# A change to a kernel

A Trainium2 kernel in Tile. Each change is traced through the code before it is run; then its result is given, and at the end why.

## The kernel

This version passes the check below. Parts that the changes do not touch are left out, as marked.

~~~python
from contextlib import ExitStack
import numpy as np
import concourse.bass as bass
import concourse.tile as tile
from concourse import mybir
from concourse.masks import make_identity
F32 = mybir.dt.float32
F32R = mybir.dt.float32r
BF = mybir.dt.bfloat16
AF = mybir.ActivationFunctionType
ALU = mybir.AluOpType
AX = mybir.AxisListType
PSUM = bass.MemoryType.PSUM
DRAM = bass.MemoryType.DRAM
T = 512
D = 128
NW = 6
WS = 96
HID = 341
CH = [(0, 128), (128, 128), (256, 85)]
BIG = 1.0e30
ISQ8 = 1.0 / float(np.sqrt(8.0))
SQ128 = float(np.sqrt(128.0))
def tables():
    f = np.float32
    half = np.arange(0, 64, 2, dtype=f)
    inv = f(1.0) / f(10000.0) ** (half / f(64))
    t = np.arange(T, dtype=f)
    fr = t[:, None] * inv[None, :]
    base = (half + f(0.4 * 64)) / f(1.4 * 64)
    power = (t - f(T // 2)) / f(32.0)
    sc = base[None, :] ** power[:, None]
    cos, sin = np.cos(fr), np.sin(fr)
    rot = np.stack(
        [
            np.concatenate([cos * sc, cos * sc], 1),
            np.concatenate([-sin * sc, sin * sc], 1),
            np.concatenate([cos / sc, cos / sc], 1),
            np.concatenate([-sin / sc, sin / sc], 1),
        ]
    ).astype(f)
    theta = f(10000.0) ** (-np.arange(0, 8, 2, dtype=f) / f(8))
    fr = t[:, None] * theta[None, :]
    rm = np.concatenate([np.cos(fr), np.sin(fr)], 1).astype(f)
    c, s = rm[:, ::2], rm[:, 1::2]
    rope = np.stack(
        [
            np.concatenate([c, s], 1),
            np.concatenate([-s, c], 1),
            np.concatenate([-c, -s], 1),
            np.concatenate([s, -c], 1),
        ]
    ).astype(f)
    tau = np.arange(64)[:, None]
    kap = np.arange(128)[None, :]
    ok = (kap >= tau) & (kap <= tau + 64)
    m = np.where(ok, 0.0, -BIG).astype(f)
    m0 = np.where(ok & (kap >= 64), 0.0, -BIG).astype(f)
    mask = np.zeros((128, 4, 128), f)
    for p in range(4):
        mask[:64, p] = m0 if p == 0 else m
        mask[64:, p] = m
    return rot, rope, mask.reshape(128, 512)
def bc_row(ap, parts):
    return ap.rearrange("(o d) -> o d", o=1).to_broadcast([parts, ap.shape[0]])
def body(ctx, tc, a):
    nc = tc.nc
    NB = a["x"].shape[0]
    V, S, G, PE = nc.vector, nc.scalar, nc.gpsimd, nc.tensor
    dma = nc.sync.dma_start
    bcp = NW * NB
    const = ctx.enter_context(tc.tile_pool(name="const", bufs=1))
    dram = ctx.enter_context(tc.tile_pool(name="dram", bufs=1, space=DRAM))
    psA = ExitStack()
    pools = [psA.enter_context(tc.tile_pool(name="psA", bufs=4, space=PSUM))]
    def pst(par, nm):
        return pools[0].tile([128, 512], F32, tag=f"ps{par}", name=nm)
    s0d = dram.tile([NB, T, D], F32, name="s0d")
    ident = const.tile([128, 128], F32, name="ident")
    make_identity(nc, ident)
    identb = const.tile([128, 128], BF, name="identb")
    V.tensor_copy(identb, ident)
    mhalf = const.tile([128, 16], F32, name="mhalf")
    G.memset(mhalf, -0.5)
    def layer_stats(pool, src, par, nm):
        st = pool.tile([128, 4, 6], F32, tag=f"st{par}", name=f"st{nm}")
        mv = pool.tile([128, 4, 2], F32, tag=f"mv{par}", name=f"mv{nm}")
        for p in range(4):
            V.bn_stats(st[:, p, :], src[:, p, :])
            V.bn_aggr(mv[:, p, :], st[:, p, :])
        ve = pool.tile([128, 4], F32, tag=f"ve{par}", name=f"ve{nm}")
        V.tensor_scalar(ve, mv[:, :, 1], 1e-5, None, ALU.add)
        rs = pool.tile([128, 4], F32, tag=f"rs{par}", name=f"rs{nm}")
        G.tensor_tensor(rs, ve, mhalf[:, 0:4], ALU.pow)
        return mv, rs
    def normalise(dst, src, mv, rs):
        for p in range(4):
            V.tensor_scalar(dst[:, p, :], src[:, p, :], mv[:, p, 0:1], rs[:, p : p + 1], ALU.subtract, ALU.mult)
    def transpose4(dst, src, par, nm, eng):
        pt = pst(par, nm)
        for p in range(4):
            PE.transpose(pt[:, p * 128 : p * 128 + 128], src(p), ident)
        eng(dst, pt)
    with ExitStack() as st:
        big = st.enter_context(tc.tile_pool(name="big", bufs=1))
        wk = st.enter_context(tc.tile_pool(name="wk", bufs=2))
        winT = big.tile([128, 256], F32, name="winT")
        dma(out=winT, in_=a["w_inT"])
        binb = big.tile([128, 256], F32, name="binb")
        dma(out=binb, in_=bc_row(a["b_in"], 128))
        bab = big.tile([bcp, 2, 128], F32, name="bab")
        dma(out=bab[:, 0, :], in_=bc_row(a["b_a"], bcp))
        dma(out=bab[:, 1, :], in_=bc_row(a["b_b"], bcp))
        woutT = big.tile([128, 2, 128], F32, name="woutT")
        dma(out=woutT, in_=a["w_outT"].rearrange("(k c) h -> c k h", k=2))
        V.tensor_scalar(woutT, woutT, 0.5, None, ALU.mult)
        boutb = big.tile([bcp, 128], F32, name="boutb")
        dma(out=boutb, in_=bc_row(a["b_out"], bcp))
        Z = big.tile([128, 256, WS], F32, name="Z")
        xnTs = []
        for i in range(2):
            t = big.tile([128, 32 + T + 64], F32, name=f"xnTp{i}")
            V.memset(t, 0.0)
            xnTs.append(t)
        for b in range(NB):
            par = b % 2
            xt = wk.tile([128, 4, 128], F32, tag="xA", name=f"xA{b}")
            dma(out=xt, in_=a["x"][b].rearrange("(n p) d -> p n d", p=128))
            mv, rs = layer_stats(wk, xt, 0, f"A{b}")
            xn = wk.tile([128, 4, 128], F32, tag="xnA", name=f"xnA{b}")
# ... lines 131 to 145 left out
        for g in range(26):
            c0 = 5 * g
            n = min(5, 128 - c0)
            tp = wk.tile([128, 2, 5, WS], F32, tag="toep", name=f"toep{g}", bufs=3)
            res = []
            for k, nm in enumerate(("wpad_a", "wpad_b")):
# ... lines 152 to 157 left out
                cv = wk.tile([bcp, 5, WS], F32, tag=f"cv{k}", name=f"cv{g}_{k}")
# ... lines 159 to 164 left out
                th = wk.tile([bcp, 5, WS], F32, tag=f"th{k}", name=f"th{g}_{k}")
# ... lines 166 to 172 left out
        for q in range(WS // 4):
            yt = wk.tile([128, 4, 2, bcp], F32, tag="yt", name=f"yt{q}")
# ... lines 175 to 185 left out
            so = wk.tile([bcp, 4, 128], F32, tag="so", name=f"so{q}")
# ... lines 187 to 191 left out
    wo = const.tile([128, 2, 4, 128], F32, name="wo")
    w1h = const.tile([128, 2, 2 * HID], F32R, name="w1h")
    w1l = const.tile([128, 2, 2 * HID], F32R, name="w1l")
    w2 = const.tile([128, 2, 3, 128], F32, name="w2")
    b1 = const.tile([128, 2, 2, 3], F32, name="b1")
    rot = const.tile([128, 2, 2, 4, 2, 64], F32, name="rot")
    maskb = const.tile([128, 512], BF, name="maskb")
    rope = const.tile([128, 4, 4, 8], F32, name="rope")
    wl1 = const.tile([128, 384], F32, name="wl1")
    bl1 = const.tile([128, 384], F32, name="bl1")
    wol1 = const.tile([128, 128], F32, name="wol1")
    bol1 = const.tile([128, 128], F32, name="bol1")
    wf1 = const.tile([128, 512], F32, name="wf1")
    wf2 = const.tile([128, 4, 128], F32, name="wf2")
    seh = const.tile([128, 512], F32R, name="seh")
    sel = const.tile([128, 512], F32R, name="sel")
    wqd = dram.tile([2, 4, 128, 2, 384], F32R, name="wqd")
    ones2 = const.tile([128, 128], F32R, name="ones2")
    with ExitStack() as st:
        sp = st.enter_context(tc.tile_pool(name="setup", bufs=1))
        onesf = sp.tile([128, 128], F32, name="onesf")
        V.memset(onesf, 1.0)
        V.tensor_copy(ones2, onesf)
        for l in range(2):
            wq = sp.tile([128, 1536], F32, name="wq", tag="wq")
            dma(out=wq, in_=a["wqkv"][l])
            wqh = sp.tile([128, 1536], F32R, name="wqh", tag="wqh")
            V.tensor_copy(wqh, wq)
            wql = sp.tile([128, 1536], F32R, name="wql", tag="wql")
# ... lines 221 to 224 left out
            w1 = sp.tile([128, 2 * HID], F32, name="w1", tag="w1")
# ... lines 226 to 231 left out
            lgb = sp.tile([128, 2], F32, name=f"lgb{l}")
# ... lines 233 to 242 left out
            qkb = sp.tile([128, 2, 64], F32, name=f"qkb{l}")
# ... lines 244 to 246 left out
            qks = sp.tile([128, 2, 64], F32, name=f"qks{l}")
            V.tensor_copy(qks[:, :, 0:32], qkb[:, :, 32:64])
            V.tensor_copy(qks[:, :, 32:64], qkb[:, :, 0:32])
            for i in range(4):
                rt = sp.tile([128, 4, 64], F32, name=f"rt{l}{i}", tag="rt", bufs=2)
# ... lines 252 to 254 left out
        mf = sp.tile([128, 512], F32, name="mf")
        dma(out=mf, in_=a["mask"])
# ... lines 257 to 259 left out
        for i, nm in enumerate("qkv"):
            dma(out=wl1[:, i * 128 : i * 128 + 128], in_=a[f"W{nm}T"])
            dma(out=bl1[:, i * 128 : i * 128 + 128], in_=bc_row(a[f"b{nm}"], 128))
        dma(out=wol1, in_=a["WoT"])
        dma(out=bol1, in_=bc_row(a["bo"], 128))
        dma(out=wf1, in_=a["wf1"])
        dma(out=wf2, in_=a["wf2"].rearrange("(j p) d -> p j d", p=128))
        gx = sp.tile([128, 2], F32, name="gx")
        dma(out=gx[:, 0:1], in_=a["gamma_x"].rearrange("(p o) -> p o", o=1))
        dma(out=gx[:, 1:2], in_=a["gamma_slot"].rearrange("(p o) -> p o", o=1))
        V.tensor_scalar(wf1, wf1, gx[:, 0:1], None, ALU.mult)
        gg = sp.tile([128, 1], F32, name="gg")
        V.tensor_tensor(gg, gx[:, 0:1], gx[:, 1:2], ALU.mult)
        se = sp.tile([128, 4, 128], F32, name="se")
        dma(out=se, in_=a["slots"].rearrange("(n p) d -> p n d", p=128))
        sq = sp.tile([128, 4, 128], F32, name="sesq")
        ss = sp.tile([128, 4], F32, name="sess")
# ... lines 277 to 279 left out
        sr = sp.tile([128, 4], F32, name="sesr")
# ... lines 281 to 284 left out
        seT = sp.tile([128, 512], F32, name="seT")
# ... lines 286 to 289 left out
    pools[0] = ctx.enter_context(tc.tile_pool(name="psB", bufs=2, space=PSUM))
    wk = ctx.enter_context(tc.tile_pool(name="wkB", bufs=2))
    pers = ctx.enter_context(tc.tile_pool(name="pers", bufs=1))
    Vt = pers.tile([128, 4, 17, 16], F32, name="Vt")
    G.memset(Vt, 1.0)
    scr = dram.tile([2, 2, 16, 4, 8, 512], F32R, name="scr")
    nbufs = {
        "s_0": 4, "s_1": 4, "s_a": 5, "s_b": 2, "q_0": 4, "q_1": 4,
        "B_0": 1, "B_1": 1, "h_0": 1, "h_1": 1, "hT_0": 1, "hT_1": 1, "wq_0": 1, "wq_1": 1,
        "rt_0": 1, "rt_1": 1, "kT_0": 1, "kT_1": 1, "qT_0": 1, "qT_1": 1, "vs_0": 1, "vs_1": 1,
        "xi_0": 3, "QS_a": 1, "KS_a": 1, "qk_a": 2, "xT_a": 1, "s1_a": 1, "x1_a": 1, "on_a": 1,
        "D_b": 1, "C_b": 1, "xr_b": 1, "xT_b": 1, "sl_b": 1,
    }
    ow = wk.tile([128, 512], F32, tag="s_a", name="ow", bufs=nbufs["s_a"])
    V.memset(ow, 1.0)
    for i in range(2):
        for k in range(2):
            dma(out=scr[i, k, :, 3].bitcast(F32), in_=ow)
    npsum = {"0": 2, "1": 2, "a": 3, "b": 1}
    cnt = [0]
    def mk(sid, b):
        def tl(shape, tag, dt=F32):
            cnt[0] += 1
            tg = f"{tag}_{sid}"
            return wk.tile(shape, dt, tag=tg, name=f"{tag}{sid}_{b}_{cnt[0]}", bufs=nbufs.get(tg, 2))
        def pt_(nm):
            cnt[0] += 1
            return pools[0].tile([128, 512], F32, tag=f"ps{sid}", name=f"{nm}{sid}_{b}_{cnt[0]}", bufs=npsum[sid])
        def quad(src, nm):
            pt = pt_(nm)
            for p in range(4):
                PE.transpose(pt[:, p * 128 : p * 128 + 128], src(p), ident)
            return pt
        def split(pt, tag):
            t = tl([128, 2, 512], tag, F32R)
            S.copy(t[:, 0, :], pt)
            V.tensor_tensor(t[:, 1, :], pt, t[:, 0, :].bitcast(F32), ALU.subtract)
            return t
        return tl, pt_, quad, split
    def mm3(out, lh, ll, rh, rl, start=True, stop=True):
        PE.matmul(out, lh, rh, start=start, stop=False)
        PE.matmul(out, lh, rl, start=False, stop=False)
        PE.matmul(out, ll, rh, start=False, stop=stop)
    def load_x(tl, b, tag):
        x = tl([128, 4, 128], tag)
        dma(out=x, in_=a["x"][b].rearrange("(n p) d -> p n d", p=128))
        return x
    def layer(b, l, xf):
        sid = str(l)
        tl, pt_, quad, split = mk(sid, b)
        def shift(src):
            h = tl([128, 4, 128], "h")
            dma(out=h[:, :, 0:64], in_=src[:, :, 0:64])
            dma(out=h[1:128, :, 64:128], in_=src[0:127, :, 64:128])
            dma(out=h[0:1, 1:4, 64:128], in_=src[127:128, 0:3, 64:128])
            G.memset(h[0:1, 0, 64:128], 0.0)
            return h
        h = shift(xf)
        hT = split(quad(lambda p: h[:, p, :], "hT"), "hT")
        oT = tl([128, 4, 512], "B")
        for c in range(4):
# ... lines 351 to 354 left out
            v = tl([128, 4, 128], "v")
            for p in range(4):
                pq = pt_("pq")
                cs = slice(p * 128, p * 128 + 128)
                mm3(pq[:, 0:384], hT[:, 0, cs], hT[:, 1, cs], wq[:, 0, :], wq[:, 1, :])
                S.copy(v[:, p, :], pq[:, 256:384])
                q3 = pq[:, 0:256].rearrange("t (g d) -> t g d", g=4)
                sq = tl([128, 4, 64], "q")
                S.activation(sq, q3, AF.Square)
                V.tensor_reduce(ss[:, p, :], sq, AX.X, ALU.add)
                t1 = tl([128, 2, 2, 64], "q")
# ... lines 366 to 374 left out
                G.tensor_tensor(
# ... lines 376 to 378 left out
            vs = tl([128, 4, 128], "vs")
            G.memset(vs[0:64, 0, :], 0.0)
            dma(out=vs[0:64, 1:4, :], in_=v[64:128, 0:3, :])
            dma(out=vs[64:128, :, :], in_=v[0:64, :, :])
            ssf = ss.rearrange("t p g -> t (p g)")
            V.tensor_scalar(ssf, ssf, 1e-24, None, ALU.max)
            y = tl([128, 4, 4], "y")
            G.tensor_tensor(y.rearrange("t p g -> t (p g)"), ssf, mhalf, ALU.pow)
            G.tensor_tensor(rt[:, :, 2:4, :], rt[:, :, 2:4, :], y[:, :, 2:4, None].to_broadcast([128, 4, 2, 64]), ALU.mult)
            qT = tl([128, 512], "qT")
            S.copy(qT, quad(lambda p: rt[:, p, 0:2, :].rearrange("t g d -> t (g d)"), "qT"))
            kT = tl([128, 512], "kT")
            S.copy(kT, quad(lambda p: rt[:, p, 2:4, :].rearrange("t g d -> t (g d)"), "kT"))
            o = tl([128, 4, 2, 64], "s")
            for hh in range(2):
                r0 = 64 * hh
                sc = pt_("sc")
                s4 = sc.rearrange("t (p k) -> t p k", p=4)
                PE.matmul(sc, identb, maskb, start=True, stop=False)
                for u in range(8):
# ... lines 399 to 406 left out
                m = tl([128, 4], "m")
                V.tensor_reduce(m, s4, AX.X, ALU.max)
                nb_ = tl([128, 4], "nb")
                V.scalar_tensor_tensor(nb_, m, -1.0, y[:, :, hh], ALU.mult, ALU.mult)
                pr = tl([128, 4, 128], "s")
                sums = tl([128, 4], "sums")
                for p in range(4):
                    S.activation(pr[:, p, :], s4[:, p, :], AF.Exp, bias=nb_[:, p : p + 1], scale=y[:, p, hh : hh + 1], accum_out=sums[:, p : p + 1])
                prT = tl([128, 512], "s")
                S.copy(prT, quad(lambda p: pr[:, p, :], "prT"))
                ri = tl([128, 4], "ri")
                V.reciprocal(ri, sums)
                po = pt_("po")
                for u in range(8):
                    q0 = 64 * (u % 2)
                    PE.matmul(
                        po[q0 : q0 + 64, (u // 2) * 64 : (u // 2) * 64 + 64],
                        prT[:, 64 * u : 64 * u + 64],
                        (v if u % 2 else vs)[:, u // 2, r0 : r0 + 64],
                        start=True, stop=True,
                    )
                V.tensor_tensor(
                    o[:, :, hh, :], po[:, 0:256].rearrange("t (p d) -> t p d", p=4),
                    ri[:, :, None].to_broadcast([128, 4, 64]), ALU.mult,
                )
            S.copy(oT[:, c, :], quad(lambda p: o[:, p].rearrange("t h d -> t (h d)"), "oT"))
        pw = pt_("pw")
        for p in range(4):
            for c in range(4):
                PE.matmul(pw[:, p * 128 : p * 128 + 128], oT[:, c, p * 128 : p * 128 + 128], wo[:, l, c, :], start=(c == 0), stop=(c == 3))
        V.tensor_tensor(xf, xf, pw.rearrange("t (p d) -> t p d", p=4), ALU.add)
        h = shift(xf)
        mv, rs = layer_stats(wk, h, f"_{sid}", f"C{b}{l}")
        normalise(h, h, mv, rs)
        hnT = split(quad(lambda p: h[:, p, :], "hnT"), "hT")
        hh = tl([128, 3, 512], "B")
        G.memset(hh[64:128, 2, :], 1.0)
        for j, (r, n) in enumerate(CH):
            pg = pt_("pg")
            cs = slice(HID + r, HID + r + n)
            mm3(pg[:n], w1h[:, l, cs], w1l[:, l, cs], hnT[:, 0, :], hnT[:, 1, :])
# ... lines 448 to 451 left out
            mm3(pa[:n], w1h[:, l, cs], w1l[:, l, cs], hnT[:, 0, :], hnT[:, 1, :])
            V.scalar_tensor_tensor(hh[:n, j, :], pa[:n], b1[:n, l, 0, j : j + 1], gl[:n], ALU.add, ALU.mult)
        pw = pt_("pw2")
        for p in range(4):
            for j, (r, n) in enumerate(CH):
                n1 = 86 if j == 2 else n
                PE.matmul(pw[:, p * 128 : p * 128 + 128], hh[:n1, j, p * 128 : p * 128 + 128], w2[:n1, l, j, :], start=(j == 0), stop=(j == 2))
        V.tensor_tensor(xf, xf, pw.rearrange("t (p d) -> t p d", p=4), ALU.add)
        return xf
    def first(b):
        tl = mk("0", b)[0]
        x = load_x(tl, b, "xi")
        mv, rs = layer_stats(wk, x, "_0", f"B{b}")
        normalise(x, x, mv, rs)
        return layer(b, 0, x)
    def second(b, g0):
        tl, pt_, quad, split = mk("a", b)
        x = load_x(tl, b, "s")
        s0 = tl([128, 4, 128], "s")
        dma(out=s0, in_=s0d[b].rearrange("(n p) d -> p n d", p=128))
        th = tl([128, 4, 128], "s")
        S.activation(th, g0, AF.Tanh, scale=0.5)
        V.scalar_tensor_tensor(th, th, 1.0, g0, ALU.add, ALU.mult)
        G.tensor_tensor(th, th, s0, ALU.mult)
        x1 = tl([128, 4, 128], "x1")
        V.scalar_tensor_tensor(x1, th, 0.5, x, ALU.mult, ALU.add)
        mv, rs = layer_stats(wk, x1, "_a", f"D{b}")
        xn1 = tl([128, 4, 128], "s")
# ... lines 480 to 487 left out
        xr = mk("b", b)[0]([128, 4, 129], "xr")
        G.memset(xr[:, :, 128:129], 1.0)
        for p in range(4):
            V.tensor_scalar(xr[:, p, 0:128], xn1[:, p, :], rr[:, p : p + 1], None, ALU.mult)
        xnT = tl([128, 512], "xT")
        S.copy(xnT, quad(lambda p: xn1[:, p, :], "xnT"))
        qk = [tl([128, 4, 128], "qk") for _ in range(2)]
        for p in range(4):
# ... lines 496 to 514 left out
        sc_ = scr[b % 2]
        QS = tl([128, 4, 512], "QS", F32R)
        KS = tl([128, 4, 512], "KS", F32R)
        for i in range(2):
# ... lines 519 to 523 left out
            for j, t in enumerate((hi, lo, hi) if i else (hi, hi, lo)):
                dma(out=sc_[i, :, j].bitcast(F32), in_=t.bitcast(F32))
            G.dma_start(out=(KS if i else QS), in_=sc_[i].rearrange("(G g) j r t -> (g j r) G t", G=4))
        mx = tl([128, 4, 4, 4], "mx")
        for G_ in range(4):
            for qt in range(4):
                for g in range(4):
                    sc = pt_("s1")
                    PE.matmul(sc, QS[32 * g : 32 * g + 24, G_, qt * 128 : qt * 128 + 128], KS[32 * g : 32 * g + 24, G_, :], start=True, stop=True)
                    V.tensor_reduce(mx[:, qt, G_, g : g + 1], sc, AX.X, ALU.max)
        pm = pt_("pm")
        for qt in range(4):
# ... lines 536 to 540 left out
        dma(out=sc_[0, :, 3, 0, :].bitcast(F32), in_=mh.bitcast(F32))
        dma(out=sc_[0, :, 3, 1, :].bitcast(F32), in_=ml.bitcast(F32))
        G.dma_start(out=QS, in_=sc_[0].rearrange("(G g) j r t -> (g j r) G t", G=4))
        on = tl([128, 4, 4, 4, 8], "on")
        for G_ in range(4):
            pv = pt_("pv")
            for kt in range(4):
                for g in range(4):
                    sc = pt_("s2")
                    PE.matmul(sc, KS[32 * g : 32 * g + 26, G_, kt * 128 : kt * 128 + 128], QS[32 * g : 32 * g + 26, G_, :], start=True, stop=True)
                    e = tl([128, 512], "s")
                    S.activation(e, sc, AF.Exp, scale=ISQ8)
                    PE.matmul(
                        pv[32 * g : 32 * g + 32, :], Vt[:, kt, 4 * G_ + g : 4 * G_ + g + 2, :].rearrange("t h r -> t (h r)"), e,
                        start=(kt == 0), stop=(kt == 3),
                    )
            ou = tl([128, 512], "s")
            S.copy(ou, pv)
            pu4 = quad(lambda p: ou[:, p * 128 : p * 128 + 128], "pu").rearrange("t (p g r) -> t p g r", p=4, g=4)
            ri = tl([128, 4, 4], "ri1")
            V.reciprocal(ri, pu4[:, :, :, 8])
            V.tensor_tensor(on[:, :, G_], pu4[:, :, :, 0:8], ri[:, :, :, None].to_broadcast([128, 4, 4, 8]), ALU.mult)
        o5 = on.rearrange("t p a g (i e) -> t p (a g) i e", e=2)
        t1 = tl([128, 4, 16, 2, 4], "s")
        t2 = tl([128, 4, 16, 2, 4], "s")
        for k_, t in ((0, t1), (1, t2)):
# ... lines 567 to 571 left out
        ao = tl([128, 4, 128], "s")
        G.tensor_tensor(ao.rearrange("t p c -> t (p c)"), t1.rearrange("t p h a i -> t (p h a i)"), t2.rearrange("t p h a i -> t (p h a i)"), ALU.add)
        aoT = tl([128, 512], "xT")
        S.copy(aoT, quad(lambda p: ao[:, p, :], "aoT"))
# ... lines 576 to 580 left out
        tl, pt_, quad, split = mk("b", b)
        xrT = split(quad(lambda p: xr[:, p, 0:128], "xrT"), "xT")
        mc = tl([128, 4], "mc")
        for st_ in range(4):
            pl = pt_("plT")
            cs = slice(st_ * 128, st_ * 128 + 128)
            mm3(pl, seh[:, cs], sel[:, cs], xrT[:, 0, :], xrT[:, 1, :])
            V.tensor_reduce(mc[:, st_ : st_ + 1], pl, AX.X, ALU.max)
        def neg_rows(m, nm):
            pm = pt_(nm)
            for k_ in range(4):
                PE.matmul(pm[0:1, k_ * 128 : k_ * 128 + 128], m[:, k_ : k_ + 1], ident, start=True, stop=True)
            rh = tl([1, 512], "s", F32R)
            S.activation(rh, pm[0:1], AF.Copy, scale=-1.0)
            rl = tl([1, 512], "s", F32R)
            V.scalar_tensor_tensor(rl, pm[0:1], -1.0, rh.bitcast(F32), ALU.mult, ALU.subtract)
            return rh, rl
        rh, rl = neg_rows(mc, "pmc")
        mr = tl([128, 4], "mr")
        Dx = tl([128, 4, 512], "D")
        for p in range(4):
            pl = pt_("pl")
            cs = slice(p * 128, p * 128 + 128)
            mm3(pl, xrT[:, 0, cs], xrT[:, 1, cs], seh, sel)
            V.tensor_reduce(mr[:, p : p + 1], pl, AX.X, ALU.max)
            PE.matmul(pl, ones2[0:1, :], rh, start=False, stop=False, skip_group_check=True)
            PE.matmul(pl, ones2[0:1, :], rl, start=False, stop=True, skip_group_check=True)
            S.activation(Dx[:, p, :], pl, AF.Exp)
        rh, rl = neg_rows(mr, "pmr")
        Cx = tl([128, 4, 512], "C")
        for st_ in range(4):
            pl = pt_("plT2")
            cs = slice(st_ * 128, st_ * 128 + 128)
            mm3(pl, seh[:, cs], sel[:, cs], xrT[:, 0, :], xrT[:, 1, :], stop=False)
            PE.matmul(pl, ones2[0:1, :], rh, start=False, stop=False)
            PE.matmul(pl, ones2[0:1, :], rl, start=False, stop=True)
            S.activation(Cx[:, st_, :], pl, AF.Exp)
        sl = tl([128, 4, 128], "sl")
        for s2 in range(2):
            psl = pt_("psl")
            for i in range(2):
                st_ = 2 * s2 + i
                for p in range(4):
                    PE.matmul(psl[:, i * 129 : i * 129 + 129], Dx[:, p, st_ * 128 : st_ * 128 + 128], xr[:, p, :], start=(p == 0), stop=(p == 3))
            rc = tl([128, 2], "rc")
            V.reciprocal(rc, psl[:, 0:258].rearrange("s (i d) -> s i d", i=2)[:, :, 128])
            for i in range(2):
                S.activation(sl[:, 2 * s2 + i, :], psl[:, i * 129 : i * 129 + 128], AF.Copy, scale=rc[:, i : i + 1])
        slT = tl([128, 512], "s")
        S.copy(slT, quad(lambda p: sl[:, p, :], "slT"))
        hf_ = tl([128, 4, 512], "D")
        for j in range(4):
            ph = pt_("ph")
            PE.matmul(ph, wf1[:, j * 128 : j * 128 + 128], slT, start=True, stop=True)
            S.activation(hf_[:, j, :], ph, AF.Gelu)
        prx = tl([128, 4, 129], "xr")
        G.memset(prx[:, :, 128:129], 1.0)
        pp = pt_("pp")
        for st_ in range(4):
            for j in range(4):
                PE.matmul(pp[:, st_ * 128 : st_ * 128 + 128], hf_[:, j, st_ * 128 : st_ * 128 + 128], wf2[:, j, :], start=(j == 0), stop=(j == 3))
        S.copy(prx[:, :, 0:128], pp.rearrange("s (a d) -> s a d", a=4))
        xo = tl([128, 4, 128], "sl")
        for s2 in range(2):
# ... lines 645 to 660 left out
        dma(out=a["out"][b].rearrange("(n p) d -> p n d", p=128), in_=xo)
    f, g = {}, {}
    for it in range(NB + 2):
        if 0 <= it - 2 < NB:
            second(it - 2, g.pop(it - 2))
        if 0 <= it - 1 < NB:
            g[it - 1] = layer(it - 1, 1, f.pop(it - 1))
        if it < NB:
            f[it] = first(it)
def arrays_of(inputs):
    g = lambda n: np.ascontiguousarray(np.asarray(inputs[n]))
    tr = lambda n: np.ascontiguousarray(np.asarray(inputs[n]).T)
    rot, rope, mask = tables()
    def wpad(n):
        w = np.asarray(inputs[n])
        return np.pad(w.reshape(w.shape[0], w.shape[2]), ((0, 0), (96, 96)))
    return {
        "x": g("L0_attn_x"),
        "w_inT": tr("L0_attn_w_in"),
        "b_in": g("L0_attn_b_in"),
        "wpad_a": wpad("L0_attn_w_a"),
        "b_a": g("L0_attn_b_a"),
        "wpad_b": wpad("L0_attn_w_b"),
        "b_b": g("L0_attn_b_b"),
        "w_outT": tr("L0_attn_w_out"),
        "b_out": g("L0_attn_b_out"),
        "wqkv": np.ascontiguousarray(g("L0_ffn_wqkv").reshape(2, 128, 3, 4, 128).transpose(0, 1, 3, 2, 4)).reshape(2, 128, 1536),
        "q_scale": g("L0_ffn_q_scale"),
        "k_scale": g("L0_ffn_k_scale"),
        "wo": g("L0_ffn_wo"),
        "ln_g": g("L0_ffn_ln_g"),
        "ln_b": g("L0_ffn_ln_b"),
        "w1": g("L0_ffn_w1"),
        "b1": g("L0_ffn_b1"),
        "w2": g("L0_ffn_w2"),
        "b2": g("L0_ffn_b2"),
        "WqT": tr("L1_attn_Wq"),
        "bq": g("L1_attn_bq"),
        "WkT": tr("L1_attn_Wk"),
        "bk": g("L1_attn_bk"),
        "WvT": tr("L1_attn_Wv"),
        "bv": g("L1_attn_bv"),
        "WoT": tr("L1_attn_Wo"),
        "bo": g("L1_attn_bo"),
        "gamma_x": g("L1_ffn_gamma_x"),
        "gamma_slot": g("L1_ffn_gamma_slot"),
        "slots": g("L1_ffn_slot_embeds").reshape(512, 128),
        "wf1": g("L1_ffn_w1"),
        "wf2": g("L1_ffn_w2"),
        "rot": rot,
        "rope": rope,
        "mask": mask,
    }
def program(arrays):
    import concourse.bacc as bacc
    nc = bacc.Bacc("TRN2", target_bir_lowering=False, num_devices=1)
    a = {}
    named = {}
    for k, v in arrays.items():
        named[f"in_{k}_dram"] = v
        a[k] = nc.dram_tensor(f"in_{k}_dram", v.shape, mybir.dt.from_np(v.dtype), kind="ExternalInput").ap()
    a["out"] = nc.dram_tensor("out_0_dram", arrays["x"].shape, F32, kind="ExternalOutput").ap()
    with tile.TileContext(nc) as tc, ExitStack() as ctx:
        body(ctx, tc, a)
    return nc, named
def kernel(**inputs):
    from concourse.bass_utils import run_bass_kernel_spmd
    nc, named = program(arrays_of(inputs))
    r = run_bass_kernel_spmd(nc, [named], core_ids=[0])
    return r.results[0]["out_0_dram"]
~~~

## The check

Each version is built for the chip and then run in the instruction-level simulator with its race detector on. The run must end, and the outputs must be finite and agree with the reference within bounds. A version can fail by a data race, a semaphore race, a deadlock, NaN or inf, wrong values, a read of memory that it has not written, or a refusal by the build. The simulator fills memory that was never written with NaN and refuses most reads of bytes that still belong to an earlier tile. Tile gives a tile its slot at its first write; tiles of one tag take their slots in the order in which the code first writes them, while other ready work may be reordered; a deadlock over slots is found when the kernel is built.

## Change 1, to the kernel above

~~~diff
--- before.py
+++ after.py
@@ -21,6 +21,11 @@
 BIG = 1.0e30
 ISQ8 = 1.0 / float(np.sqrt(8.0))
 SQ128 = float(np.sqrt(128.0))
+DBG = False
+LTOT = 96.0
+ATOT = 133.0
+MTOT = 33.0
+PLAN = [("L0", 0.0, 0.98), ("L0b", 1.03, 0.98), ("L1", 2.06, 0.98), ("M", 2.16, 0.8)]
 def tables():
     f = np.float32
     half = np.arange(0, 64, 2, dtype=f)
@@ -287,36 +292,34 @@
         V.tensor_copy(seh, seT)
         V.tensor_tensor(sel, seT, seh.bitcast(F32), ALU.subtract)
     psA.close()
-    pools[0] = ctx.enter_context(tc.tile_pool(name="psB", bufs=2, space=PSUM))
+    pools[0] = ctx.enter_context(tc.tile_pool(name="psB", bufs=1, space=PSUM))
     wk = ctx.enter_context(tc.tile_pool(name="wkB", bufs=2))
     pers = ctx.enter_context(tc.tile_pool(name="pers", bufs=1))
     Vt = pers.tile([128, 4, 17, 16], F32, name="Vt")
     G.memset(Vt, 1.0)
     scr = dram.tile([2, 2, 16, 4, 8, 512], F32R, name="scr")
     nbufs = {
-        "s_0": 4, "s_1": 4, "s_a": 5, "s_b": 2, "q_0": 4, "q_1": 4,
-        "B_0": 1, "B_1": 1, "h_0": 1, "h_1": 1, "hT_0": 1, "hT_1": 1, "wq_0": 1, "wq_1": 1,
-        "rt_0": 1, "rt_1": 1, "kT_0": 1, "kT_1": 1, "qT_0": 1, "qT_1": 1, "vs_0": 1, "vs_1": 1,
-        "xi_0": 3, "QS_a": 1, "KS_a": 1, "qk_a": 2, "xT_a": 1, "s1_a": 1, "x1_a": 1, "on_a": 1,
-        "D_b": 1, "C_b": 1, "xr_b": 1, "xT_b": 1, "sl_b": 1,
+        "s0": 5, "q0": 4, "B0": 2, "h0": 2, "hT0": 2, "wq0": 2, "rt0": 2, "kT0": 4, "qT0": 4, "vs0": 4, "v0": 4, "y0": 5, "xi0": 3,
+        "sa": 5, "QSa": 1, "KSa": 1, "qka": 2, "xTa": 1, "s1a": 1, "x1a": 1, "ona": 1,
+        "sb": 2, "Db": 1, "Cb": 1, "xrb": 1, "xTb": 1, "slb": 1,
     }
-    ow = wk.tile([128, 512], F32, tag="s_a", name="ow", bufs=nbufs["s_a"])
+    npsum = {"pq": 1, "sc": 2, "tr": 2, "s": 2, "pv": 1}
+    ow = wk.tile([128, 512], F32, tag="sa", name="ow", bufs=nbufs["sa"])
     V.memset(ow, 1.0)
     for i in range(2):
         for k in range(2):
             dma(out=scr[i, k, :, 3].bitcast(F32), in_=ow)
-    npsum = {"0": 2, "1": 2, "a": 3, "b": 1}
     cnt = [0]
-    def mk(sid, b):
+    def mk(sid, b, dflt):
         def tl(shape, tag, dt=F32):
             cnt[0] += 1
-            tg = f"{tag}_{sid}"
+            tg = f"{tag}{sid}"
             return wk.tile(shape, dt, tag=tg, name=f"{tag}{sid}_{b}_{cnt[0]}", bufs=nbufs.get(tg, 2))
-        def pt_(nm):
+        def pt_(nm, tag=dflt):
             cnt[0] += 1
-            return pools[0].tile([128, 512], F32, tag=f"ps{sid}", name=f"{nm}{sid}_{b}_{cnt[0]}", bufs=npsum[sid])
-        def quad(src, nm):
-            pt = pt_(nm)
+            return pools[0].tile([128, 512], F32, tag=tag, name=f"{nm}{sid}_{b}_{cnt[0]}", bufs=npsum[tag])
+        def quad(src, nm, tag=dflt):
+            pt = pt_(nm, tag)
             for p in range(4):
                 PE.transpose(pt[:, p * 128 : p * 128 + 128], src(p), ident)
             return pt
@@ -334,9 +337,14 @@
         x = tl([128, 4, 128], tag)
         dma(out=x, in_=a["x"][b].rearrange("(n p) d -> p n d", p=128))
         return x
-    def layer(b, l, xf):
-        sid = str(l)
-        tl, pt_, quad, split = mk(sid, b)
+    def layer(b, l, box):
+        tl, pt_, quad, split = mk("0", b, "tr")
+        if l == 0:
+            xf = load_x(tl, b, "xi")
+            mv, rs = layer_stats(wk, xf, "_0", f"B{b}")
+            normalise(xf, xf, mv, rs)
+            box[b] = xf
+        xf = box[b]
         def shift(src):
             h = tl([128, 4, 128], "h")
             dma(out=h[:, :, 0:64], in_=src[:, :, 0:64])
@@ -345,23 +353,25 @@
             G.memset(h[0:1, 0, 64:128], 0.0)
             return h
         h = shift(xf)
+        yield 4
         hT = split(quad(lambda p: h[:, p, :], "hT"), "hT")
         oT = tl([128, 4, 512], "B")
-        for c in range(4):
+        yield 2
+        def proj(c):
             wq = tl([128, 2, 384], "wq", F32R)
             G.dma_start(out=wq, in_=wqd[l, c])
             ss = tl([128, 4, 4], "ss")
             rt = tl([128, 4, 4, 64], "rt")
-            v = tl([128, 4, 128], "v")
+            v = tl([128, 4, 2, 65], "v")
+            G.memset(v[:, :, :, 64:65], 1.0)
             for p in range(4):
-                pq = pt_("pq")
+                pq = pt_("pq", "pq")
                 cs = slice(p * 128, p * 128 + 128)
                 mm3(pq[:, 0:384], hT[:, 0, cs], hT[:, 1, cs], wq[:, 0, :], wq[:, 1, :])
-                S.copy(v[:, p, :], pq[:, 256:384])
                 q3 = pq[:, 0:256].rearrange("t (g d) -> t g d", g=4)
                 sq = tl([128, 4, 64], "q")
                 S.activation(sq, q3, AF.Square)
-                V.tensor_reduce(ss[:, p, :], sq, AX.X, ALU.add)
+                S.copy(v[:, p, :, 0:64], pq[:, 256:384].rearrange("t (h d) -> t h d", h=2))
                 t1 = tl([128, 2, 2, 64], "q")
                 V.tensor_tensor(
                     t1, pq[:, 0:256].rearrange("t (i h d) -> t i h d", i=2, h=2),
@@ -372,27 +382,35 @@
                     t2, pq[:, 0:256].rearrange("t (i h s d) -> t i h s d", i=2, h=2, s=2)[:, :, :, ::-1, :],
                     rot[:, l, 1, p].rearrange("t i (s d) -> t i s d", s=2)[:, :, None, :, :].to_broadcast([128, 2, 2, 2, 32]), ALU.mult,
                 )
+                V.tensor_reduce(ss[:, p, :], sq, AX.X, ALU.add)
                 G.tensor_tensor(
                     rt[:, p].rearrange("t g d -> t (g d)"), t1.rearrange("t i h d -> t (i h d)"),
                     t2.rearrange("t i h s d -> t (i h s d)"), ALU.add,
                 )
-            vs = tl([128, 4, 128], "vs")
-            G.memset(vs[0:64, 0, :], 0.0)
-            dma(out=vs[0:64, 1:4, :], in_=v[64:128, 0:3, :])
-            dma(out=vs[64:128, :, :], in_=v[0:64, :, :])
+                yield 1.3
+            vs = tl([128, 4, 2, 65], "vs")
+            G.memset(vs[0:64, 0], 0.0)
+            dma(out=vs[0:64, 1:4], in_=v[64:128, 0:3])
+            dma(out=vs[64:128], in_=v[0:64])
             ssf = ss.rearrange("t p g -> t (p g)")
             V.tensor_scalar(ssf, ssf, 1e-24, None, ALU.max)
             y = tl([128, 4, 4], "y")
             G.tensor_tensor(y.rearrange("t p g -> t (p g)"), ssf, mhalf, ALU.pow)
             G.tensor_tensor(rt[:, :, 2:4, :], rt[:, :, 2:4, :], y[:, :, 2:4, None].to_broadcast([128, 4, 2, 64]), ALU.mult)
+            yield 1
             qT = tl([128, 512], "qT")
             S.copy(qT, quad(lambda p: rt[:, p, 0:2, :].rearrange("t g d -> t (g d)"), "qT"))
+            yield 1
             kT = tl([128, 512], "kT")
             S.copy(kT, quad(lambda p: rt[:, p, 2:4, :].rearrange("t g d -> t (g d)"), "kT"))
+            yield 1
+            pj[c] = (qT, kT, v, vs, y)
+        def attend(c):
+            qT, kT, v, vs, y = pj.pop(c)
             o = tl([128, 4, 2, 64], "s")
             for hh in range(2):
                 r0 = 64 * hh
-                sc = pt_("sc")
+                sc = pt_("sc", "sc")
                 s4 = sc.rearrange("t (p k) -> t p k", p=4)
                 PE.matmul(sc, identb, maskb, start=True, stop=False)
                 for u in range(8):
@@ -404,43 +422,55 @@
                         kT[r0 : r0 + 64, 64 * (u - 1) + k0 : 64 * (u + 1)],
                         start=False, stop=(u >= 6),
                     )
+                yield 1.2
                 m = tl([128, 4], "m")
                 V.tensor_reduce(m, s4, AX.X, ALU.max)
                 nb_ = tl([128, 4], "nb")
                 V.scalar_tensor_tensor(nb_, m, -1.0, y[:, :, hh], ALU.mult, ALU.mult)
                 pr = tl([128, 4, 128], "s")
-                sums = tl([128, 4], "sums")
                 for p in range(4):
-                    S.activation(pr[:, p, :], s4[:, p, :], AF.Exp, bias=nb_[:, p : p + 1], scale=y[:, p, hh : hh + 1], accum_out=sums[:, p : p + 1])
+                    S.activation(pr[:, p, :], s4[:, p, :], AF.Exp, bias=nb_[:, p : p + 1], scale=y[:, p, hh : hh + 1])
+                yield 1.5
                 prT = tl([128, 512], "s")
                 S.copy(prT, quad(lambda p: pr[:, p, :], "prT"))
-                ri = tl([128, 4], "ri")
-                V.reciprocal(ri, sums)
+                yield 0.8
                 po = pt_("po")
+                po3 = po[:, 0:260].rearrange("t (p d) -> t p d", p=4)
                 for u in range(8):
                     q0 = 64 * (u % 2)
                     PE.matmul(
-                        po[q0 : q0 + 64, (u // 2) * 64 : (u // 2) * 64 + 64],
+                        po3[q0 : q0 + 64, u // 2, :],
                         prT[:, 64 * u : 64 * u + 64],
-                        (v if u % 2 else vs)[:, u // 2, r0 : r0 + 64],
+                        (v if u % 2 else vs)[:, u // 2, hh, :],
                         start=True, stop=True,
                     )
-                V.tensor_tensor(
-                    o[:, :, hh, :], po[:, 0:256].rearrange("t (p d) -> t p d", p=4),
-                    ri[:, :, None].to_broadcast([128, 4, 64]), ALU.mult,
-                )
+                ri = tl([128, 4], "ri")
+                V.reciprocal(ri, po3[:, :, 64])
+                V.tensor_tensor(o[:, :, hh, :], po3[:, :, 0:64], ri[:, :, None].to_broadcast([128, 4, 64]), ALU.mult)
+                yield 0.8
             S.copy(oT[:, c, :], quad(lambda p: o[:, p].rearrange("t h d -> t (h d)"), "oT"))
+            yield 0.8
+        pj = {}
+        yield from proj(0)
+        for c in range(4):
+            if c < 3:
+                yield from proj(c + 1)
+            yield from attend(c)
         pw = pt_("pw")
         for p in range(4):
             for c in range(4):
                 PE.matmul(pw[:, p * 128 : p * 128 + 128], oT[:, c, p * 128 : p * 128 + 128], wo[:, l, c, :], start=(c == 0), stop=(c == 3))
         V.tensor_tensor(xf, xf, pw.rearrange("t (p d) -> t p d", p=4), ALU.add)
+        yield 4
         h = shift(xf)
-        mv, rs = layer_stats(wk, h, f"_{sid}", f"C{b}{l}")
+        yield 3
+        mv, rs = layer_stats(wk, h, "_0", f"C{b}{l}")
         normalise(h, h, mv, rs)
+        yield 3
         hnT = split(quad(lambda p: h[:, p, :], "hnT"), "hT")
         hh = tl([128, 3, 512], "B")
         G.memset(hh[64:128, 2, :], 1.0)
+        yield 2
         for j, (r, n) in enumerate(CH):
             pg = pt_("pg")
             cs = slice(HID + r, HID + r + n)
@@ -451,21 +481,17 @@
             cs = slice(r, r + n)
             mm3(pa[:n], w1h[:, l, cs], w1l[:, l, cs], hnT[:, 0, :], hnT[:, 1, :])
             V.scalar_tensor_tensor(hh[:n, j, :], pa[:n], b1[:n, l, 0, j : j + 1], gl[:n], ALU.add, ALU.mult)
+            yield 1.5
         pw = pt_("pw2")
         for p in range(4):
             for j, (r, n) in enumerate(CH):
                 n1 = 86 if j == 2 else n
                 PE.matmul(pw[:, p * 128 : p * 128 + 128], hh[:n1, j, p * 128 : p * 128 + 128], w2[:n1, l, j, :], start=(j == 0), stop=(j == 2))
         V.tensor_tensor(xf, xf, pw.rearrange("t (p d) -> t p d", p=4), ALU.add)
-        return xf
-    def first(b):
-        tl = mk("0", b)[0]
-        x = load_x(tl, b, "xi")
-        mv, rs = layer_stats(wk, x, "_0", f"B{b}")
-        normalise(x, x, mv, rs)
-        return layer(b, 0, x)
-    def second(b, g0):
-        tl, pt_, quad, split = mk("a", b)
+        yield 3
+    def second(b, box, xrs, prs):
+        g0 = box.pop(b)
+        tl, pt_, quad, split = mk("a", b, "s")
         x = load_x(tl, b, "s")
         s0 = tl([128, 4, 128], "s")
         dma(out=s0, in_=s0d[b].rearrange("(n p) d -> p n d", p=128))
@@ -475,6 +501,7 @@
         G.tensor_tensor(th, th, s0, ALU.mult)
         x1 = tl([128, 4, 128], "x1")
         V.scalar_tensor_tensor(x1, th, 0.5, x, ALU.mult, ALU.add)
+        yield 3
         mv, rs = layer_stats(wk, x1, "_a", f"D{b}")
         xn1 = tl([128, 4, 128], "s")
         normalise(xn1, x1, mv, rs)
@@ -485,12 +512,15 @@
         rr = tl([128, 4], "rr")
         G.tensor_tensor(rr, nn, mhalf[:, 0:4], ALU.pow)
         V.tensor_scalar(rr, rr, SQ128, None, ALU.mult)
-        xr = mk("b", b)[0]([128, 4, 129], "xr")
+        xr = mk("b", b, "s")[0]([128, 4, 129], "xr")
         G.memset(xr[:, :, 128:129], 1.0)
         for p in range(4):
             V.tensor_scalar(xr[:, p, 0:128], xn1[:, p, :], rr[:, p : p + 1], None, ALU.mult)
+        xrs[b] = xr
+        yield 3
         xnT = tl([128, 512], "xT")
         S.copy(xnT, quad(lambda p: xn1[:, p, :], "xnT"))
+        yield 1
         qk = [tl([128, 4, 128], "qk") for _ in range(2)]
         for p in range(4):
             py = pt_("py")
@@ -512,6 +542,7 @@
                 Vt[:, p, 0:16, 0:8], t1f[:, 256:384].rearrange("t (h i) -> t h i", i=8),
                 t2f[:, 256:384].rearrange("t (h i) -> t h i", i=8), ALU.add,
             )
+            yield 2
         sc_ = scr[b % 2]
         QS = tl([128, 4, 512], "QS", F32R)
         KS = tl([128, 4, 512], "KS", F32R)
@@ -524,6 +555,8 @@
             for j, t in enumerate((hi, lo, hi) if i else (hi, hi, lo)):
                 dma(out=sc_[i, :, j].bitcast(F32), in_=t.bitcast(F32))
             G.dma_start(out=(KS if i else QS), in_=sc_[i].rearrange("(G g) j r t -> (g j r) G t", G=4))
+            yield 3
+        yield 4
         mx = tl([128, 4, 4, 4], "mx")
         for G_ in range(4):
             for qt in range(4):
@@ -531,6 +564,7 @@
                     sc = pt_("s1")
                     PE.matmul(sc, QS[32 * g : 32 * g + 24, G_, qt * 128 : qt * 128 + 128], KS[32 * g : 32 * g + 24, G_, :], start=True, stop=True)
                     V.tensor_reduce(mx[:, qt, G_, g : g + 1], sc, AX.X, ALU.max)
+                    yield 0.7
         pm = pt_("pm")
         for qt in range(4):
             PE.transpose(pm[:16, qt * 128 : qt * 128 + 128], mx[:, qt].rearrange("t a b -> t (a b)"), ident)
@@ -541,25 +575,32 @@
         dma(out=sc_[0, :, 3, 0, :].bitcast(F32), in_=mh.bitcast(F32))
         dma(out=sc_[0, :, 3, 1, :].bitcast(F32), in_=ml.bitcast(F32))
         G.dma_start(out=QS, in_=sc_[0].rearrange("(G g) j r t -> (g j r) G t", G=4))
+        yield 10
         on = tl([128, 4, 4, 4, 8], "on")
         for G_ in range(4):
-            pv = pt_("pv")
+            pv = pt_("pv", "pv")
             for kt in range(4):
+                es = []
                 for g in range(4):
                     sc = pt_("s2")
                     PE.matmul(sc, KS[32 * g : 32 * g + 26, G_, kt * 128 : kt * 128 + 128], QS[32 * g : 32 * g + 26, G_, :], start=True, stop=True)
                     e = tl([128, 512], "s")
                     S.activation(e, sc, AF.Exp, scale=ISQ8)
+                    es.append(e)
+                    yield 0.6
+                for g in range(4):
                     PE.matmul(
-                        pv[32 * g : 32 * g + 32, :], Vt[:, kt, 4 * G_ + g : 4 * G_ + g + 2, :].rearrange("t h r -> t (h r)"), e,
+                        pv[32 * g : 32 * g + 32, :], Vt[:, kt, 4 * G_ + g : 4 * G_ + g + 2, :].rearrange("t h r -> t (h r)"), es[g],
                         start=(kt == 0), stop=(kt == 3),
                     )
             ou = tl([128, 512], "s")
             S.copy(ou, pv)
+            yield 0.5
             pu4 = quad(lambda p: ou[:, p * 128 : p * 128 + 128], "pu").rearrange("t (p g r) -> t p g r", p=4, g=4)
             ri = tl([128, 4, 4], "ri1")
             V.reciprocal(ri, pu4[:, :, :, 8])
             V.tensor_tensor(on[:, :, G_], pu4[:, :, :, 0:8], ri[:, :, :, None].to_broadcast([128, 4, 4, 8]), ALU.mult)
+            yield 0.8
         o5 = on.rearrange("t p a g (i e) -> t p (a g) i e", e=2)
         t1 = tl([128, 4, 16, 2, 4], "s")
         t2 = tl([128, 4, 16, 2, 4], "s")
@@ -571,6 +612,7 @@
                 )
         ao = tl([128, 4, 128], "s")
         G.tensor_tensor(ao.rearrange("t p c -> t (p c)"), t1.rearrange("t p h a i -> t (p h a i)"), t2.rearrange("t p h a i -> t (p h a i)"), ALU.add)
+        yield 3
         aoT = tl([128, 512], "xT")
         S.copy(aoT, quad(lambda p: ao[:, p, :], "aoT"))
         pw = pt_("pwo")
@@ -578,68 +620,9 @@
             PE.matmul(pw[:, p * 128 : p * 128 + 128], aoT[:, p * 128 : p * 128 + 128], wol1, start=True, stop=True)
         s1 = tl([128, 4, 128], "s1")
         V.tensor_tensor(s1, pw.rearrange("t (p d) -> t p d", p=4), bol1[:, None, :].to_broadcast([128, 4, 128]), ALU.add)
-        tl, pt_, quad, split = mk("b", b)
-        xrT = split(quad(lambda p: xr[:, p, 0:128], "xrT"), "xT")
-        mc = tl([128, 4], "mc")
-        for st_ in range(4):
-            pl = pt_("plT")
-            cs = slice(st_ * 128, st_ * 128 + 128)
-            mm3(pl, seh[:, cs], sel[:, cs], xrT[:, 0, :], xrT[:, 1, :])
-            V.tensor_reduce(mc[:, st_ : st_ + 1], pl, AX.X, ALU.max)
-        def neg_rows(m, nm):
-            pm = pt_(nm)
-            for k_ in range(4):
-                PE.matmul(pm[0:1, k_ * 128 : k_ * 128 + 128], m[:, k_ : k_ + 1], ident, start=True, stop=True)
-            rh = tl([1, 512], "s", F32R)
-            S.activation(rh, pm[0:1], AF.Copy, scale=-1.0)
-            rl = tl([1, 512], "s", F32R)
-            V.scalar_tensor_tensor(rl, pm[0:1], -1.0, rh.bitcast(F32), ALU.mult, ALU.subtract)
-            return rh, rl
-        rh, rl = neg_rows(mc, "pmc")
-        mr = tl([128, 4], "mr")
-        Dx = tl([128, 4, 512], "D")
-        for p in range(4):
-            pl = pt_("pl")
-            cs = slice(p * 128, p * 128 + 128)
-            mm3(pl, xrT[:, 0, cs], xrT[:, 1, cs], seh, sel)
-            V.tensor_reduce(mr[:, p : p + 1], pl, AX.X, ALU.max)
-            PE.matmul(pl, ones2[0:1, :], rh, start=False, stop=False, skip_group_check=True)
-            PE.matmul(pl, ones2[0:1, :], rl, start=False, stop=True, skip_group_check=True)
-            S.activation(Dx[:, p, :], pl, AF.Exp)
-        rh, rl = neg_rows(mr, "pmr")
-        Cx = tl([128, 4, 512], "C")
-        for st_ in range(4):
-            pl = pt_("plT2")
-            cs = slice(st_ * 128, st_ * 128 + 128)
-            mm3(pl, seh[:, cs], sel[:, cs], xrT[:, 0, :], xrT[:, 1, :], stop=False)
-            PE.matmul(pl, ones2[0:1, :], rh, start=False, stop=False)
-            PE.matmul(pl, ones2[0:1, :], rl, start=False, stop=True)
-            S.activation(Cx[:, st_, :], pl, AF.Exp)
-        sl = tl([128, 4, 128], "sl")
-        for s2 in range(2):
-            psl = pt_("psl")
-            for i in range(2):
-                st_ = 2 * s2 + i
-                for p in range(4):
-                    PE.matmul(psl[:, i * 129 : i * 129 + 129], Dx[:, p, st_ * 128 : st_ * 128 + 128], xr[:, p, :], start=(p == 0), stop=(p == 3))
-            rc = tl([128, 2], "rc")
-            V.reciprocal(rc, psl[:, 0:258].rearrange("s (i d) -> s i d", i=2)[:, :, 128])
-            for i in range(2):
-                S.activation(sl[:, 2 * s2 + i, :], psl[:, i * 129 : i * 129 + 128], AF.Copy, scale=rc[:, i : i + 1])
-        slT = tl([128, 512], "s")
-        S.copy(slT, quad(lambda p: sl[:, p, :], "slT"))
-        hf_ = tl([128, 4, 512], "D")
-        for j in range(4):
-            ph = pt_("ph")
-            PE.matmul(ph, wf1[:, j * 128 : j * 128 + 128], slT, start=True, stop=True)
-            S.activation(hf_[:, j, :], ph, AF.Gelu)
-        prx = tl([128, 4, 129], "xr")
-        G.memset(prx[:, :, 128:129], 1.0)
-        pp = pt_("pp")
-        for st_ in range(4):
-            for j in range(4):
-                PE.matmul(pp[:, st_ * 128 : st_ * 128 + 128], hf_[:, j, st_ * 128 : st_ * 128 + 128], wf2[:, j, :], start=(j == 0), stop=(j == 3))
-        S.copy(prx[:, :, 0:128], pp.rearrange("s (a d) -> s a d", a=4))
+        yield 2
+        Cx, prx = prs.pop(b)
+        tl, pt_, quad, split = mk("b", b, "s")
         xo = tl([128, 4, 128], "sl")
         for s2 in range(2):
             pu = pt_("puo")
@@ -658,15 +641,105 @@
             G.tensor_tensor(th, th, s1[:, 2 * s2 : 2 * s2 + 2, :], ALU.mult)
             for i in range(2):
                 V.scalar_tensor_tensor(xo[:, 2 * s2 + i, :], th[:, i, :], rc[:, i : i + 1], x1[:, 2 * s2 + i, :], ALU.mult, ALU.add)
+            yield 2
         dma(out=a["out"][b].rearrange("(n p) d -> p n d", p=128), in_=xo)
-    f, g = {}, {}
-    for it in range(NB + 2):
-        if 0 <= it - 2 < NB:
-            second(it - 2, g.pop(it - 2))
-        if 0 <= it - 1 < NB:
-            g[it - 1] = layer(it - 1, 1, f.pop(it - 1))
-        if it < NB:
-            f[it] = first(it)
+        yield 0
+    def moe(b, xrs, prs):
+        xr = xrs.pop(b)
+        tl, pt_, quad, split = mk("b", b, "s")
+        xrT = split(quad(lambda p: xr[:, p, 0:128], "xrT"), "xT")
+        yield 1
+        mc = tl([128, 4], "mc")
+        for st_ in range(4):
+            pl = pt_("plT")
+            cs = slice(st_ * 128, st_ * 128 + 128)
+            mm3(pl, seh[:, cs], sel[:, cs], xrT[:, 0, :], xrT[:, 1, :])
+            V.tensor_reduce(mc[:, st_ : st_ + 1], pl, AX.X, ALU.max)
+            yield 1
+        def neg_rows(m, nm):
+            pm = pt_(nm)
+            for k_ in range(4):
+                PE.matmul(pm[0:1, k_ * 128 : k_ * 128 + 128], m[:, k_ : k_ + 1], ident, start=True, stop=True)
+            rh = tl([1, 512], "s", F32R)
+            S.activation(rh, pm[0:1], AF.Copy, scale=-1.0)
+            rl = tl([1, 512], "s", F32R)
+            V.scalar_tensor_tensor(rl, pm[0:1], -1.0, rh.bitcast(F32), ALU.mult, ALU.subtract)
+            return rh, rl
+        rh, rl = neg_rows(mc, "pmc")
+        yield 2
+        mr = tl([128, 4], "mr")
+        Dx = tl([128, 4, 512], "D")
+        for p in range(4):
+            pl = pt_("pl")
+            cs = slice(p * 128, p * 128 + 128)
+            mm3(pl, xrT[:, 0, cs], xrT[:, 1, cs], seh, sel)
+            V.tensor_reduce(mr[:, p : p + 1], pl, AX.X, ALU.max)
+            PE.matmul(pl, ones2[0:1, :], rh, start=False, stop=False, skip_group_check=True)
+            PE.matmul(pl, ones2[0:1, :], rl, start=False, stop=True, skip_group_check=True)
+            S.activation(Dx[:, p, :], pl, AF.Exp)
+            yield 1.5
+        rh, rl = neg_rows(mr, "pmr")
+        yield 2
+        Cx = tl([128, 4, 512], "C")
+        for st_ in range(4):
+            pl = pt_("plT2")
+            cs = slice(st_ * 128, st_ * 128 + 128)
+            mm3(pl, seh[:, cs], sel[:, cs], xrT[:, 0, :], xrT[:, 1, :], stop=False)
+            PE.matmul(pl, ones2[0:1, :], rh, start=False, stop=False)
+            PE.matmul(pl, ones2[0:1, :], rl, start=False, stop=True)
+            S.activation(Cx[:, st_, :], pl, AF.Exp)
+            yield 1.2
+        sl = tl([128, 4, 128], "sl")
+        for s2 in range(2):
+            psl = pt_("psl")
+            for i in range(2):
+                st_ = 2 * s2 + i
+                for p in range(4):
+                    PE.matmul(psl[:, i * 129 : i * 129 + 129], Dx[:, p, st_ * 128 : st_ * 128 + 128], xr[:, p, :], start=(p == 0), stop=(p == 3))
+            rc = tl([128, 2], "rc")
+            V.reciprocal(rc, psl[:, 0:258].rearrange("s (i d) -> s i d", i=2)[:, :, 128])
+            for i in range(2):
+                S.activation(sl[:, 2 * s2 + i, :], psl[:, i * 129 : i * 129 + 128], AF.Copy, scale=rc[:, i : i + 1])
+            yield 2
+        slT = tl([128, 512], "s")
+        S.copy(slT, quad(lambda p: sl[:, p, :], "slT"))
+        yield 1
+        hf_ = tl([128, 4, 512], "D")
+        for j in range(4):
+            ph = pt_("ph")
+            PE.matmul(ph, wf1[:, j * 128 : j * 128 + 128], slT, start=True, stop=True)
+            S.activation(hf_[:, j, :], ph, AF.Gelu)
+            yield 1
+        prx = tl([128, 4, 129], "xr")
+        G.memset(prx[:, :, 128:129], 1.0)
+        pp = pt_("pp")
+        for st_ in range(4):
+            for j in range(4):
+                PE.matmul(pp[:, st_ * 128 : st_ * 128 + 128], hf_[:, j, st_ * 128 : st_ * 128 + 128], wf2[:, j, :], start=(j == 0), stop=(j == 3))
+        S.copy(prx[:, :, 0:128], pp.rearrange("s (a d) -> s a d", a=4))
+        prs[b] = (Cx, prx)
+        yield 4
+    import heapq
+    box, xrs, prs = {}, {}, {}
+    heap = []
+    TOT = {"L0": LTOT, "L1": ATOT, "M": MTOT}
+    for b in range(NB):
+        for k, (nm, st, ln) in enumerate(PLAN):
+            heap.append([b + st, k, b, nm, ln, 0.0, None])
+    heapq.heapify(heap)
+    while heap:
+        t, k, b, nm, ln, acc, gen = heapq.heappop(heap)
+        if gen is None:
+            gen = {"L0": lambda: layer(b, 0, box), "L0b": lambda: layer(b, 1, box), "L1": lambda: second(b, box, xrs, prs), "M": lambda: moe(b, xrs, prs)}[nm]()
+        try:
+            w = next(gen)
+        except StopIteration:
+            if DBG and b == 0:
+                print(nm, acc)
+            continue
+        tot = TOT[nm[:2]]
+        assert acc + w <= tot * 1.0001, (nm, acc + w)
+        heapq.heappush(heap, [t + w / tot * ln, k, b, nm, ln, acc + w, gen])
 def arrays_of(inputs):
     g = lambda n: np.ascontiguousarray(np.asarray(inputs[n]))
     tr = lambda n: np.ascontiguousarray(np.asarray(inputs[n]).T)
~~~

### Trace

1. Hunks in order.
- Constants `DBG`, `LTOT`, `ATOT`, `MTOT`, `PLAN`.
- Pool `psB`, `nbufs` and `npsum`: layers 0 and 1 now share sid "0". PSUM tags become pq 1, sc 2, tr 2, s 2, pv 1.
- `mk` takes a default PSUM tag.
- `layer` becomes a generator with `box`. `proj(c)` runs one head pair ahead of `attend(c)`. `v` and `vs` become [128,4,2,65] with a ones column. `sums` and `accum_out` go, and the denominator is read from `po3[:, :, 64]`.
- `second` becomes a generator with four `e` tiles collected in `es`. The slot mixture moves to `moe`, linked through `xrs` and `prs`.
- The driver becomes a heap over `PLAN`.

2. PSUM. Each tile is [128,512] F32, one 2 KiB bank. 1+2+2+2+1 = 8 banks, and the Trainium skill's PSUM page gives 8. `psA.close()` comes before `psB`. It fits exactly.

3. Work sums against `assert acc + w <= tot * 1.0001`.
- `layer`: 4+2 = 6; four `proj` of 4·1.3+3 = 8.2 give 32.8; four `attend` of 2·4.3+0.8 = 9.4 give 37.6; then 4+3+3+2 = 12, 3·1.5 = 4.5, and 3. Total 95.9, under 96.
- `second`: 3+3+1+8+6+4 = 25; 64·0.7 = 44.8; 10; 4·(9.6+0.5+0.8) = 43.6; 3+2+4+0 = 9. Total 132.4, under 133.
- `moe`: 1+4+2+6+2+4.8+4+1+4+4 = 32.8, under 33.

`TOT[nm[:2]]` maps "L0b" to "L0". Heap entries differ in (k, b), so generators are never compared.

4. Are `box`, `xrs` and `prs` filled before they are taken?
- L0(b) emits its last code at b+92.9/96·0.98 = b+0.948. L0b(b) starts at b+1.03 and emits last at b+1.978. L1(b) pops `box` at b+2.06.
- `xrs[b]` is set at work 3, b+2.082; M(b) pops it at b+2.16.
- `prs[b]` is set at work 28.8, b+2.858; L1(b) pops it at work 128.4, b+3.006.
- L1(b) ends at b+3.036 and L1(b+1) begins at b+3.06.

All ordered.

5. Slots of sid "0". L0(b+1) (call it A) and L0b(b) (B) have identical yields, with B lagging by 0.03·96/0.98 = 2.94 units. L0b(b-1) stops emitting code that touches tiles at b+0.978, before L0(b+1) starts at b+1. So only two streams overlap.
- `xi0` (3): at b+2.0 the tiles for b, b+1 and b+2 are live. x(b) is last read in the first segment of L1(b), b+2.06, before x(b+3).
- `h0` (2): one per stream. The second `h` lives 6 units, then `quad` reads it.
- `hT0` (2) and `B0` (2): one per stream. A's `hh` comes 10 units after its `pw`, past B's `pw` at +2.94.
- `wq0`: 3.9 units live. `rt0`: 7.2 live against at least 8.2 between allocations, one per stream, two slots.
- `ss0`: 5.2 live, two slots.
- `qT0`, `kT0`, `v0`, `vs0` (4): proj 0, proj 1, attend 0, proj 2 leaves at most two per stream. `y0` has 5 for 4.

6. Is `s0` (5) short, since one stream can hold `o`, `pr` and `prT`? From an attend's start, A holds pr 1.2–2.7, prT 2.7–3.5, o 3.5–8.6, pr 5.5–7.0, prT 7.0–7.8. B has the same plus 2.94, so its o is 6.44–11.54. At 7.0 the live tiles are A's three and B's o, four. At 10.6 B holds o and prT while A's next attend makes pr, three. Five slots suffice. The line that allocates `gl` is left out; that phase holds no `o` or `pr`.

7. PSUM lifetimes. `sc` crosses one yield (1.2), one per stream, two slots. `pq`, and the printed uses of tr and s, are written and consumed within a segment. `pv` spans segments but only one L1 runs, and `S.copy(ou, pv)` precedes the next `pv`. The rotation holds.

8. Single-slot tags of a and b.
- `xrb`: xr(b) at b+2.082 is last read by the `psl` matmuls. `prx` follows in the same generator and is last used in L1(b) near b+3.02. xr(b+1) comes at b+3.082.
- `Cb` ends near b+3.02, before M(b+1) at b+3.16. `slb`: `sl`, then `xo`, whose DMA is emitted at b+3.036.
- `Db`: `hf_` is written after the `Dx` reads. `sb` (2): each `rh`, `rl` pair is dead before the next pair or `slT`.
- `sa` (5): four `e` tiles, all read before the next `kt`.

In code order every tag fits, and same-tag first writes follow code order, so the earliest unscheduled instruction can always get its slot. No cycle forms.

9. Attention values. `G.memset(v[:, :, :, 64:65], 1.0)` and the four copies into `v[:, p, :, 0:64]` cover v. vs[0:64,0] is zeroed; rows 0–63 of p=1..3 come from v[64:128, 0:3]; rows 64–127 come from v[0:64]. All bytes are written before `po`. For u=0 the zeroed ones column meets probabilities masked by `m0`, which are zero, so the sum is unchanged. For u=7 (odd) v is read at p=3, and row 64 of each slice carries the ones. The denominator equals the old `sums`.

10. `po3` matmuls: 65 columns at offset 65p, 260 in all, in one bank. The last run is columns 195–259, and q0 0 and 64 fill all 128 partitions. Could `start=True` on one slice destroy another? The PSUM page says it clears bits and not data, and each slice is finished by its one matmul. The fp32 operand starts are 4-byte multiples, so odd offsets are legal. `V.reciprocal(ri, po3[:, :, 64])` is a VectorE PSUM read with SBUF output. The following multiply has a single PSUM input.

11. SBUF bytes per partition.
- const: about 41,488 plus padding. `Vt`: 4,352.
- sid 0: s 10240, q 4096, B 16384, h 4096, hT 8192, wq 6144, rt 8192, kT 8192, qT 8192, vs 8320, v 8320, y 320, xi 6144 = 96,832.
- sid a: 10240+8192+8192+4096+4·2048 = 38,912.
- sid b: 4096+8192+8192+2064+4096+2048 = 28,688.

Sum 210,272. Printed small tags (stats, ss, m, nb, ri, mx, rc and the like) add about 2.1 KB, near 212,400. The SBUF page gives 224−16 KiB, 212,992. The same count for the old version is about 207,650 plus some 3.1 KB of small tags, so a two-slot 2 KiB tag hidden in left-out lines would already have overflowed it. A hidden tag of several hundred bytes could matter; none is visible. It fits narrowly.

12. The remaining places. `QS` is reloaded only after the row-3 DMAs, through tracked tiles. `Vt` is rewritten only by the next L1, after the earlier `pv` matmuls. `attend`'s `hh` is local and does not overwrite the layer's `hh` tile. `pj` is bound before `proj(0)` runs. Nothing breaks.

13. No fault was found. The riskiest new access is the denominator read of `po3[:, :, 64]`, closed by the `v` memset together with the `vs` copies. The residual risk is the SBUF margin, with part of the layer left out. The forecast is a pass.

Verdict before the run: it passes the check (chance of passing: 85 in 100).

### Result

The version passed the check.

## Why change 1 passed

A near version deadlocked:

~~~text
DeadlockException: Deadlock detected!
Tile xrb_0_1224_6830 (needed by I-6831, InstMemset from kernel.py::714) is waiting for a slot of tag 'xrb' of pool 'wkB' (bufs=1); all of that tag's slots are held by xrb_0_616_4741.
Tile xi0_3_1280_7105 (needed by I-7106, InstDMACopy from kernel.py::338) is waiting for a slot of tag 'xi0' of pool 'wkB' (bufs=3); all of that tag's slots are held by xi0_0_1_2293, xi0_1_197_3077, xi0_2_588_4625.
Tile v0_0_277_3334 (needed by I-3335, InstMemset from kernel.py::366) is waiting for a slot of tag 'v0' of pool 'wkB' (bufs=3); all of that tag's slots are held by v0_0_225_3174, v0_1_206_3120, v0_1_257_3275.
[cut]
~~~

From that version to this one:

~~~diff
--- before.py
+++ after.py
@@ -22,9 +22,9 @@
 ISQ8 = 1.0 / float(np.sqrt(8.0))
 SQ128 = float(np.sqrt(128.0))
-DBG = True
-LTOT = 98.0
-ATOT = 152.0
-MTOT = 36.0
-PLAN = [("L0", 0.0, 1.0), ("L0b", 1.03, 1.0), ("L1", 2.06, 1.0), ("M", 2.16, 0.85)]
+DBG = False
+LTOT = 96.0
+ATOT = 133.0
+MTOT = 33.0
+PLAN = [("L0", 0.0, 0.98), ("L0b", 1.03, 0.98), ("L1", 2.06, 0.98), ("M", 2.16, 0.8)]
 def tables():
     f = np.float32
@@ -300,6 +300,6 @@
     scr = dram.tile([2, 2, 16, 4, 8, 512], F32R, name="scr")
     nbufs = {
-        "s0": 6, "q0": 6, "B0": 2, "h0": 2, "hT0": 2, "wq0": 2, "rt0": 2, "kT0": 3, "qT0": 3, "vs0": 3, "v0": 3, "xi0": 3,
-        "sa": 6, "QSa": 1, "KSa": 1, "qka": 2, "xTa": 1, "s1a": 1, "x1a": 1, "ona": 1,
+        "s0": 5, "q0": 4, "B0": 2, "h0": 2, "hT0": 2, "wq0": 2, "rt0": 2, "kT0": 4, "qT0": 4, "vs0": 4, "v0": 4, "y0": 5, "xi0": 3,
+        "sa": 5, "QSa": 1, "KSa": 1, "qka": 2, "xTa": 1, "s1a": 1, "x1a": 1, "ona": 1,
         "sb": 2, "Db": 1, "Cb": 1, "xrb": 1, "xTb": 1, "slb": 1,
     }
~~~

The place most likely to break is the slot count of the tiles that `pj[c] = (qT, kT, v, vs, y)` carries from `proj` to `attend`. `yield from proj(c + 1)` is written before `yield from attend(c)`, so one stream holds two sets. `("L0b", 1.03, 0.98)` puts layer 1 of one batch 2.94 units behind layer 0 of the next, on the same tags, so four sets are live. `"kT0": 4, "qT0": 4, "vs0": 4, "v0": 4, "y0": 5` covers that.

The near version gave the first four tags 3 slots and `y0` the default 2. Its message shows `v0_0_277_3334` waiting while `v0_0_225_3174`, `v0_1_206_3120` and `v0_1_257_3275` hold every `v0` slot: two sets of batch 1, one of batch 0. Those are freed by `attend` code written later, which needs `tr` tiles queued behind the stalled `proj`. `y0` at 2 would likely block the same way, at the third `y`; the visible message does not name it. The `xi0` and `xrb` waits are likely consequences.

The lag was 0.03·98/1.0 = 2.94 there too, so the slots decide. The deciding rule, that same-tag first writes keep code order, is the stated check; Tile's build found the cycle.

On a chip. No chip run of this version is shown, and a pass in the simulator leaves that open.

The trace in hindsight. Step 5 decided it: "at most two per stream" over two overlapping streams, four slots, `y0` 5. One slip, in step 9: "row 64 of each slice carries the ones"; the ones are column 64, on every row, by `v[:, :, :, 64:65]`. The conclusion there stands. Step 13 named the denominator read as riskiest, although the near run broke on the slots of step 5. The sums of steps 3 and 11 recount correctly (95.9, 132.4, 32.8; 210,272 bytes). The result settles the space doubt of step 11, whose small tags were estimated. Step 6 rested on a left-out `gl` line, and the `sb` count of step 8 partly on left-out lines of the last loop in `second`.

To carry over. When generators share tile tags and one runs a stage ahead, count live tiles per tag as streams times sets held, and check each tag, including those left on the default, against code order.
